# A change to a kernel

A Trainium2 kernel in raw Bass. Each change is traced through the code before it is run; then its result is given, and at the end why.

## The inputs

The reference program's inputs, by name, type and shape:

~~~text
x: float32 [32, 32, 256]
itok_B_0_7: int32 [32]
fside_8xS_0: float32 [8, 32]
L0_cond_weights: float32 [8, 32, 32]
L0_attn_W_qkv: float32 [256, 768]
L0_attn_b_qkv: float32 [768]
L0_attn_W_out: float32 [256, 256]
L0_attn_b_out: float32 [256]
L0_cond2_Wg: float32 [256, 1024]
L0_cond2_Wu: float32 [256, 1024]
L0_cond2_Wd: float32 [1024, 256]
L0_cond2_Ag: float32 [8, 256, 16]
L0_cond2_Bg: float32 [8, 16, 1024]
L0_cond2_Au: float32 [8, 256, 16]
L0_cond2_Bu: float32 [8, 16, 1024]
L0_cond2_Ad: float32 [8, 1024, 16]
L0_cond2_Bd: float32 [8, 16, 256]
L0_ffn_W1: float32 [1024, 256]
L0_ffn_W2: float32 [256, 1024]
L0_ffn_W3: float32 [1024, 256]
~~~

## The kernel

This version passes the check below. Parts that the changes do not touch are left out, as marked.

~~~python
from contextlib import ExitStack
import numpy as np
import concourse.bass as bass
from concourse import mybir
F32 = mybir.dt.float32
F32R = mybir.dt.float32r
BF16 = mybir.dt.bfloat16
I32 = mybir.dt.int32
ALU = mybir.AluOpType
ACT = mybir.ActivationFunctionType
AX = mybir.AxisListType
P = 128
B, T, D = 32, 32, 256
TOK = B * T
HALVES = 2
NG = TOK // P
HT = TOK // HALVES
BH = B // HALVES
SLOTS = P // T
GROUPS = BH // SLOTS
DC = D // P
NH, DH = 16, 16
PAIRS = P // (2 * DH)
QUADS = PAIRS // 2
QR = P // QUADS
TILES_S = DC * QUADS
N, R = 8, 16
H = 1024
HC = H // P
SCALE = 1.0 / DH
MASKED = -1e30
C_CAUSAL = 0
C_NROW = C_CAUSAL + T
C_NCOL = C_NROW + N
C_PCOL = C_NCOL + 1
C_PAR = C_PCOL + 1
C_FOUR = C_PAR + 2
C_SLOT = C_FOUR + 4
C_COND = C_SLOT + SLOTS
C_FSIDE = C_COND + T * N
C_BIAS = C_FSIDE + T
C_END = C_BIAS + 4 * DC
B_Q, B_K, B_V, B_O = (C_BIAS + i * DC for i in range(4))
W_Q, W_K, W_V, W_OUT, W_A, W_GU = 0, 1, 2, 3, 4, 5
W_D0 = W_GU + HC
W_AD, W_D1, W_BD = W_D0 + 1, W_D0 + 2, W_D0 + 3
W_F = W_BD + 1
BATCHES = W_F + HC
COLS = ([DC * DC * P] * 5 + [(DC + 1) * 2 * P] * HC + [HC * P] * 3 + [DC * P] + [DC * 2 * P] * HC)
RING = 6144
STAGES = 3
STAGE_COLS = max(COLS)
STARTS = [sum(COLS[:i]) for i in range(BATCHES)]
def ring_places():
    places, live, at = [], [], 0
    for n, cols in enumerate(COLS):
        if at + cols > RING:
            at = 0
        need = max([m + 1 for m, lo, hi in live if lo < at + cols and at < hi], default=0)
        live = [(m, lo, hi) for m, lo, hi in live if m + 1 > need] + [(n, at, at + cols)]
        places.append((at, need))
        at += cols
    return places
PLACES = ring_places()
WARM_UP = 12
def psum_tiles():
    names = [("xc", s, c) for s in range(HALVES) for c in range(DC)]
    def qkv(s):
        return [(name, s, m) for m in range(DC) for name in ("q", "k")] + [
            ("v", s, j) for j in range(GROUPS // 2)]
    def scores(s):
        return [("s", s, i) for i in range(TILES_S)]
    names += qkv(0) + [("fold", 0, j) for j in range(4)] + scores(0) + qkv(1) + scores(1)
    names += [("y", s, i) for s in range(HALVES) for i in range(SLOTS)]
    names += [("o", s, m) for s in range(HALVES) for m in range(DC)]
    names += [("z", s, a) for s in range(HALVES) for a in range(2)]
    names += [(a, s, m) for m in range(HC) for a in ("gate", "up") for s in range(HALVES)]
    names += [(a, s, 0) for a in ("d0", "zd", "d1") for s in range(HALVES)]
    names += [(a, s, m) for m in range(HC) for a in ("f1", "f3") for s in range(HALVES)]
    names += [("w2", s, m) for m in range(DC) for s in range(HALVES)]
    return {name: (n % 8, n // 8) for n, name in enumerate(names)}
TILES = psum_tiles()
LAST_USE = ([("q", 1, 1), ("k", 1, 1), ("v", 1, 1), ("o", 1, 1), ("z", 1, 1)]
            + [("up", 1, m) for m in range(HC)] + [("zd", 1, 0)] * 2 + [("d1", 1, 0)] * 2
            + [("f3", 1, m) for m in range(HC)])
GATED = [(name, s, m) for name in ("up", "f3") for m in range(HC) for s in range(HALVES)]
PRODUCTS = ([("z", s, a) for s in range(HALVES) for a in range(2)] + GATED[:2 * HC]
            + [("zd", s, 0) for s in range(HALVES)] + GATED[2 * HC:])
def build(nc, index, first, x_slots, w_stream, matrices, w2_t, x_feat, out):
    with ExitStack() as ctx:
        def sb(name, shape, dt=F32):
            return ctx.enter_context(nc.sbuf_tensor(name, shape, dt))
        def sem(name):
            return ctx.enter_context(nc.semaphore(name))
        const = sb("const", [P, C_END])
        matrix = sb("matrix", [P, 2 * P])
        index_i = sb("index_i", [P, NG + B], I32)
# ... lines 98 to 107 left out
        k_bias = sb("k_bias", [P, DC, 4])
# ... lines 109 to 114 left out
        raw = sb("raw", [P, STAGES, STAGE_COLS])
        tmp_a = sb("tmp_a", [P, 4, HT])
        tmp_b = sb("tmp_b", [P, 4, HT])
        w_hi = sb("w_hi", [P, RING], F32R)
        w_lo = sb("w_lo", [P, RING], F32R)
# ... lines 120 to 122 left out
        act_lo = sb("act_lo", [P, DC, TOK], F32R)
        aux_hi = sb("aux_hi", [P, DC, TOK], F32R)
        aux_lo = sb("aux_lo", [P, DC, TOK], F32R)
        with ExitStack() as early:
            def eb(name, shape, dt=F32):
                return early.enter_context(nc.sbuf_tensor(name, shape, dt))
            q_t = eb("q_t", [P, DC, TOK])
            k_x = eb("k_x", [P, HALVES, DC, BH, 4, T])
            v_tok = eb("v_tok", [P, NG, D])
            prob = eb("prob", [P, HALVES, TILES_S, 16, T])
        h_hi = sb("h_hi", [P, HC, TOK], F32R)
        h_lo = sb("h_lo", [P, HC, TOK], F32R)
        flat_t = k_x[:, 0].rearrange("p c b e t -> p (c b e t)")
        prob_t = flat_t.rearrange("p (s i r q) -> p s i r q", s=HALVES, i=TILES_S, q=T)
        x_slot = flat_t[:, 0:2048].rearrange("p (g d) -> p g d", d=D)
        cond_prod = flat_t[:, 2048:4096].rearrange("p (g d n) -> p g d n", d=T, n=N)
        cond_all = const[:, C_COND:C_COND + T * N].rearrange("p (d n) -> p d n", n=N)
        fside = const[0:N, C_FSIDE:C_FSIDE + T]
        cond_blk = prob[:, 1, 0:2].rearrange("p i r k -> p (i r k)").rearrange("p (g j d) -> p g j d", j=SLOTS, d=T)
        fb_hi, fb_lo = (w[0:N, RING - TOK:RING].rearrange("p (b d) -> p b d", d=T) for w in (w_hi, w_lo))
        idx_slot = index_f[:, 0:NG]
        idx_row = index_f[:, NG:NG + B]
        parity = const[:, C_PAR:C_PAR + 2]
        four = const[:, C_FOUR:C_FOUR + 4]
        banks = [ctx.enter_context(nc.psum_tensor(f"bank{i}", [P, HT], F32)) for i in range(8)]
        index_loaded = sem("index_loaded")
        const_loaded = sem("const_loaded")
        matrix_loaded = sem("matrix_loaded")
        x_loaded = [sem(f"x_loaded{s}") for s in range(HALVES)]
        resid_loaded = sem("resid_loaded")
# ... lines 153 to 171 left out
        adapter_made = sem("adapter_made")
        k_bias_made = sem("k_bias_made")
        w2_raw_hi = sem("w2_raw_hi")
        w2_raw_split = sem("w2_raw_split")
# ... lines 176 to 178 left out
        w2_split = sem("w2_split")
        max_made = sem("max_made")
        exp_made = sem("exp_made")
        sum_made = sem("sum_made")
        inv_made = sem("inv_made")
        normed = sem("normed")
        prob_t_made = sem("prob_t_made")
        y_even = sem("y_even")
        y_hi_made = sem("y_hi_made")
        y_split = sem("y_split")
        x1_hi_made = sem("x1_hi_made")
        x1_split = sem("x1_split")
        prod_hi_made = sem("prod_hi_made")
        prod_split = sem("prod_split")
# ... lines 193 to 195 left out
        Z, GU, ZD, FF = 0, 4, 4 + 2 * HC, 6 + 2 * HC
        LAST = FF + 2 * HC
        def tile(name, s, m):
            return banks[TILES[name, s, m][0]]
        def wait_full(eng, name, s, m):
            bank, before = TILES[name, s, m]
            eng.wait_ge(bank_full[bank], before + 1)
        def full(ins, name, s, m):
            ins.then_inc(bank_full[TILES[name, s, m][0]], 1)
        def free(ins, name, s, m):
            ins.then_inc(bank_free[TILES[name, s, m][0]], 1)
        def wait_read(eng, name, s, m):
            bank, before = TILES[name, s, m]
            eng.wait_ge(bank_free[bank], before + 1)
        def half(s):
            return slice(s * HT, (s + 1) * HT)
        def by_slot(s, j):
            return q_t[:, :, half(s)].rearrange("p c (g j t) -> p j c g t", g=GROUPS, j=SLOTS)[:, j]
        def f32(ap):
            return ap.bitcast(F32)
        block = ctx.enter_context(nc.Block())
        @block.sync
        def _(sp):
            sp.dma_start(index_i[:, :], index).then_inc(index_loaded, 16)
            sp.dma_start(const[:, :], first).then_inc(const_loaded, 16)
            def load_weights(n):
                if n >= STAGES:
                    sp.wait_ge(w_lo_made, n - STAGES + 1)
                sp.dma_start(raw[:, n % STAGES, 0:COLS[n]], w_stream[:, STARTS[n]:STARTS[n] + COLS[n]])\
                  .then_inc(raw_loaded[n % STAGES], 16)
# ... lines 226 to 239 left out
        def _(pe):
            def claim(name, s, m):
                bank, before = TILES[name, s, m]
                if before:
                    pe.wait_ge(bank_free[bank], before)
                return banks[bank]
            def weights(n):
                pe.wait_ge(w_lo_made, n + 1)
                at = PLACES[n][0]
                return w_hi[:, at:at + COLS[n]], w_lo[:, at:at + COLS[n]]
            def unit(w, u):
                return w[0][:, u * P:(u + 1) * P], w[1][:, u * P:(u + 1) * P]
            def both(tiles, w, xs, start, stop):
                last = []
                for ps, (x_hi, _) in zip(tiles, xs):
                    pe.matmul(ps[:, :], w[0], x_hi, start=start, stop=False)
                for ps, (_, x_lo) in zip(tiles, xs):
                    pe.matmul(ps[:, :], w[0], x_lo, start=False, stop=False)
                for ps, (x_hi, _) in zip(tiles, xs):
                    last.append(pe.matmul(ps[:, :], w[1], x_hi, start=False, stop=stop))
                return last
            def rows(hi, lo, c, ss=(0, 1)):
                return [(hi[:, c, half(s)], lo[:, c, half(s)]) for s in ss]
# ... lines 263 to 282 left out
            def qkv(s):
                for c in range(DC):
                    wait_read(pe, "xc", s, c)
                for m in range(DC):
                    for name, n in (("q", W_Q), ("k", W_K)):
                        w = weights(n)
                        ps = claim(name, s, m)
                        for c in range(DC):
                            last = both([ps], unit(w, m * DC + c), rows(act_hi, act_lo, c, [s]),
                                        c == 0, c == DC - 1)
                        full(last[0], name, s, m)
                w = weights(W_V)
                for j in range(GROUPS // 2):
                    ps = claim("v", s, j)
                    for g2 in range(2):
                        for c in range(DC):
                            at = s * HT + (2 * j + g2) * P
                            x_hi, x_lo = act_hi[:, c, at:at + P], act_lo[:, c, at:at + P]
                            wv = [a[:, c * D:(c + 1) * D] for a in w]
                            o = ps[:, g2 * D:(g2 + 1) * D]
                            pe.matmul(o, x_hi, wv[0], start=(c == 0), stop=False)
                            pe.matmul(o, x_hi, wv[1], start=False, stop=False)
                            last = pe.matmul(o, x_lo, wv[0], start=False, stop=(c == DC - 1))
                    full(last, "v", s, j)
            def scores(s):
                pe.wait_ge(ident_made, 1)
                pe.wait_ge(causal_made, 1)
                for c in range(DC):
                    tiles = [claim("s", s, QUADS * c + i) for i in range(QUADS)]
                    for ps in tiles:
                        pe.matmul(ps[:, :], ident_bf[:, :], causal_bf[:, :, :], start=True, stop=False,
                                  skip_group_check=True)
                    wait_read(pe, "q", s, c)
                    wait_read(pe, "k", s, c)
                    for i in range(QUADS):
                        q = slice(QR * i, QR * i + QR)
                        for g in range(GROUPS):
                            for j in range(SLOTS):
                                b = g * SLOTS + j
                                end = g == GROUPS - 1 and j == SLOTS - 1
                                last = pe.matmul(tiles[i][32 * j:32 * j + 32, g * 4 * T:(g + 1) * 4 * T],
                                                 q_t[q, c, (s * BH + b) * T:(s * BH + b + 1) * T],
                                                 k_x[q, s, c, b], start=False, stop=end, skip_group_check=True)
                        full(last, "s", s, QUADS * c + i)
            def fold():
                pe.wait_ge(had_made, 1)
                for j in range(4):
                    ps = claim("fold", 0, j)
                    pe.wait_ge(w2_raw_split, j + 1)
                    pe.matmul(ps[:, :], had[:, :], w2_hi[:, 2 * j:2 * j + 2, :], start=True, stop=False)
                    full(pe.matmul(ps[:, :], had[:, :], w2_lo[:, 2 * j:2 * j + 2, :], start=False, stop=True),
                         "fold", 0, j)
            def values(s):
                tiles = [claim("y", s, j) for j in range(SLOTS)]
                for j in range(GROUPS // 2):
                    wait_read(pe, "v", s, j)
                for c in range(DC):
                    pe.wait_ge(prob_t_made, TILES_S * s + QUADS * (c + 1))
                    for g in range(GROUPS):
                        for j in range(SLOTS):
                            rows_ = slice(32 * j, 32 * j + 32)
                            for i in range(PAIRS):
                                o = tiles[j][32 * i:32 * i + 32, :].rearrange(
                                    "p (h c g t) -> p c g h t", h=2, c=DC, g=GROUPS)[:, c, g]
                                r = g * 4 + i % 2 * 2
                                last = pe.matmul(o, v_tok[rows_, s * GROUPS + g, c * P + 32 * i:c * P + 32 * i + 32],
                                                 prob_t[rows_, s, QUADS * c + i // 2, r:r + 2], start=True,
                                                 stop=True, skip_group_check=True)
                            if c == DC - 1 and g == GROUPS - 1:
                                full(last, "y", s, j)
            def project(s):
                w = weights(W_OUT)
                for m in range(DC):
                    ps = claim("o", s, m)
                    pe.wait_ge(y_split, DC * (s + 1))
                    for c in range(DC):
                        last = both([ps], unit(w, m * DC + c), rows(aux_hi, aux_lo, c, [s]), c == 0, c == DC - 1)
                    full(last[0], "o", s, m)
            def adapters_in(s):
                w = weights(W_A)
                for a in range(2):
                    ps = claim("z", s, a)
                    pe.wait_ge(x1_split, DC * (s + 1))
                    for c in range(DC):
                        last = both([ps], unit(w, a * DC + c), rows(act_hi, act_lo, c, [s]), c == 0, c == DC - 1)
                    full(last[0], "z", s, a)
            qkv(0)
            fold()
# ... lines 371 to 433 left out
        def _(act):
            for s in range(HALVES):
                act.dma_start(x_slot[:, s * GROUPS:(s + 1) * GROUPS, :],
                              x_slots[:, s * GROUPS:(s + 1) * GROUPS, :]).then_inc(x_loaded[s], 16)
            def split_weights(n):
                act.wait_ge(raw_loaded[n % STAGES], 16 * (n // STAGES + 1))
                at, need = PLACES[n]
                if need:
                    wait_full(act, *LAST_USE[need - 1])
                act.activation(w_hi[:, at:at + COLS[n]], raw[:, n % STAGES, 0:COLS[n]], ACT.Copy)\
                   .then_inc(w_hi_made, 1)
            split_weights(W_Q)
            split_weights(W_K)
            split_weights(W_V)
            for s in range(HALVES):
                for c in range(DC):
                    wait_full(act, "xc", s, c)
                    act.activation(act_hi[:, c, half(s)], tile("xc", s, c)[:, :], ACT.Copy)\
                       .then_inc(xc_hi_made, 1)
            def evacuate_qv(s):
                for m in range(DC):
                    wait_full(act, "q", s, m)
                    free(act.activation(q_t[:, m, half(s)], tile("q", s, m)[:, :], ACT.Identity,
                                        bias=const[:, B_Q + m:B_Q + m + 1]), "q", s, m)
                for j in range(GROUPS // 2):
                    wait_full(act, "v", s, j)
                    g = s * GROUPS + 2 * j
                    free(act.activation(v_tok[:, g:g + 2, :], tile("v", s, j)[:, :].rearrange(
                        "p (g d) -> p g d", g=2), ACT.Copy), "v", s, j)
            def exps(s):
                for i in range(TILES_S):
                    wait_read(act, "s", s, i)
                    act.activation(prob[:, s, i], prob[:, s, i], ACT.Exp, scale=SCALE).then_inc(exp_made, 1)
            for j in range(4):
                act.wait_ge(w2_loaded, 16)
                act.activation(w2_hi[:, 2 * j:2 * j + 2, :].rearrange("p k d -> p (k d)"), tmp_b[:, j, :],
                               ACT.Copy).then_inc(w2_raw_hi, 1)
            evacuate_qv(0)
            for j in range(4):
                wait_full(act, "fold", 0, j)
                free(act.activation(tmp_a[:, j, :], tile("fold", 0, j)[:, :], ACT.Copy), "fold", 0, j)
            split_weights(W_OUT)
            split_weights(W_A)
            exps(0)
            evacuate_qv(1)
            split_weights(W_GU)
            exps(1)
            split_weights(W_GU + 1)
            for j in range(4):
                act.wait_ge(butterfly, 6)
                part = w2_hi[:, 2 * j:2 * j + 2, :].rearrange("p k d -> p (k d)")
                act.activation(part, tmp_b[:, j, :], ACT.Copy).then_inc(w2_hi_made, 1)
            def attention_out(s):
                for j in range(SLOTS):
                    wait_full(act, "y", s, j)
                    ps = tile("y", s, j)[:, :].rearrange("p (h c g t) -> p h c g t", h=2, c=DC, g=GROUPS)
                    act.activation(by_slot(s, j), ps[:, 0], ACT.Copy, scale=parity[:, 0:1])\
                       .then_inc(y_even, 1)
                for c in range(DC):
                    for j in range(SLOTS):
                        wait_read(act, "y", s, j)
                    act.activation(aux_hi[:, c, half(s)], q_t[:, c, half(s)], ACT.Identity,
                                   bias=const[:, B_V + c:B_V + c + 1]).then_inc(y_hi_made, 1)
            attention_out(0)
            attention_out(1)
            for s in range(HALVES):
                for m in range(DC):
                    wait_read(act, "o", s, m)
                    act.activation(act_hi[:, m, half(s)], resid[:, m, half(s)], ACT.Copy)\
                       .then_inc(x1_hi_made, 1)
            def product_hi(n, dst):
                wait_read(act, *PRODUCTS[n])
                act.activation(dst, tmp_b[:, n % 4, :], ACT.Copy).then_inc(prod_hi_made, 1)
            def silu(n, name, s, m):
                if n == 0:
                    act.wait_ge(butterfly, 6)
                if n >= 4:
                    wait_read(act, *GATED[n - 4])
                wait_full(act, name, s, m)
                free(act.activation(tmp_a[:, n % 4, :], tile(name, s, m)[:, :], ACT.Silu), name, s, m)
            for n in range(4):
                product_hi(Z + n, aux_hi[:, n % 2, half(n // 2)])
            split_weights(W_GU + 2)
            for m in range(HC):
                for s in range(HALVES):
# ... lines 519 to 539 left out
        def _(dve):
# ... lines 541 to 550 left out
            for s in range(HALVES):
                g = slice(s * GROUPS, (s + 1) * GROUPS)
                dve.wait_ge(setup, 2)
                dve.tensor_tensor(cond_prod[:, g], cond_all.unsqueeze(1).to_broadcast([P, GROUPS, T, N]),
                                  onehot_slot[:, g, :].unsqueeze(2).to_broadcast([P, GROUPS, T, N]),
                                  ALU.mult).then_inc(prod_cond, 1)
                dve.wait_ge(prod_cond, s + 1)
                dve.tensor_reduce(cond_sel[:, g], cond_prod[:, g], AX.X, ALU.add).then_inc(sel_made, 1)
                dve.wait_ge(sel_made, s + 1)
                dve.tensor_tensor(cond_blk[:, g], cond_sel[:, g].unsqueeze(2)
                                  .to_broadcast([P, GROUPS, SLOTS, T]),
                                  const[:, C_SLOT:C_SLOT + SLOTS].unsqueeze(1).unsqueeze(3)
                                  .to_broadcast([P, GROUPS, SLOTS, T]), ALU.mult).then_inc(blk_made, 1)
            dve.tensor_scalar(adapter_mask[:, :], idx_row, const[:, C_NCOL:C_NCOL + 1], None,
                              ALU.is_equal).then_inc(adapter_made, 1)
            dve.tensor_tensor(k_bias[:, :, :], const[:, B_K:B_K + DC].unsqueeze(2).to_broadcast([P, DC, 4]),
                              four.unsqueeze(1).to_broadcast([P, DC, 4]), ALU.mult).then_inc(k_bias_made, 1)
            dve.tensor_copy(causal_bf[:, :, :], const[:, C_CAUSAL:C_CAUSAL + T].unsqueeze(1)
                            .to_broadcast([P, 16, T])).then_inc(causal_made, 1)
            dve.wait_ge(matrix_loaded, 16)
            dve.tensor_copy(had[:, :], matrix[:, 0:P]).then_inc(had_made, 1)
            dve.tensor_copy(ident_bf[:, :], matrix[:, P:2 * P]).then_inc(ident_made, 1)
            for s in range(HALVES):
                for c in range(DC):
                    dve.wait_ge(xc_hi_made, DC * s + c + 1)
                    free(dve.tensor_tensor(act_lo[:, c, half(s)], tile("xc", s, c)[:, :],
                                           f32(act_hi[:, c, half(s)]), ALU.subtract), "xc", s, c)
            def keys(s):
                dve.wait_ge(k_bias_made, 1)
                for m in range(DC):
                    wait_full(dve, "k", s, m)
                    ps = tile("k", s, m)[:, :].rearrange("p (b t) -> p b t", t=T)
                    for e in range(4):
                        last = dve.tensor_scalar(k_x[:, s, m, :, e], ps, four[:, e:e + 1],
                                                 k_bias[:, m, e:e + 1], ALU.mult, ALU.add)
                    free(last, "k", s, m)
            def maxima(s):
                for i in range(TILES_S):
                    n = TILES_S * s + i
                    wait_full(dve, "s", s, i)
                    ps = tile("s", s, i)[:, :].rearrange("p (r k) -> p r k", k=T)
                    dve.tensor_reduce(row_max[:, s, i, :], ps, AX.X, ALU.max).then_inc(max_made, 1)
                    dve.wait_ge(max_made, n + 1)
                    free(dve.tensor_tensor(prob[:, s, i], ps, row_max[:, s, i, :].unsqueeze(2)
                                           .to_broadcast([P, 16, T]), ALU.subtract), "s", s, i)
            def normalise(s):
                for i in range(TILES_S):
                    n = TILES_S * s + i
                    dve.wait_ge(exp_made, n + 1)
                    dve.tensor_reduce(row_sum[:, s, i, :], prob[:, s, i], AX.X, ALU.add).then_inc(sum_made, 1)
                    dve.wait_ge(sum_made, n + 1)
                    dve.reciprocal(row_inv[:, s, i, :], row_sum[:, s, i, :]).then_inc(inv_made, 1)
            def turn(s):
                for i in range(TILES_S):
                    dve.wait_ge(normed, TILES_S * s + i + 1)
                    dve.transpose(prob_t[:, s, i].rearrange("p r k -> p (r k)"),
                                  prob[:, s, i].rearrange("p r k -> p (r k)")).then_inc(prob_t_made, 1)
            keys(0)
            maxima(0)
            keys(1)
            normalise(0)
            turn(0)
            maxima(1)
            normalise(1)
            turn(1)
            for s in range(HALVES):
                for j in range(SLOTS):
                    dve.wait_ge(y_even, SLOTS * s + j + 1)
                    ps = tile("y", s, j)[:, :].rearrange("p (h c g t) -> p h c g t", h=2, c=DC, g=GROUPS)
                    for c in range(DC):
                        y = by_slot(s, j)[:, c]
                        last = dve.scalar_tensor_tensor(out=y, in0=ps[:, 1, c], scalar=parity[:, 1:2], in1=y,
                                                        op0=ALU.mult, op1=ALU.add)
                    free(last, "y", s, j)
                for c in range(DC):
                    dve.wait_ge(y_hi_made, DC * s + c + 1)
                    dve.scalar_tensor_tensor(out=aux_lo[:, c, half(s)], in0=q_t[:, c, half(s)],
                                             scalar=const[:, B_V + c:B_V + c + 1],
                                             in1=f32(aux_hi[:, c, half(s)]), op0=ALU.add,
                                             op1=ALU.subtract).then_inc(y_split, 1)
            def first_residual(s):
                for m in range(DC):
                    wait_full(dve, "o", s, m)
                    free(dve.scalar_tensor_tensor(out=resid[:, m, half(s)], in0=tile("o", s, m)[:, :],
                                                  scalar=const[:, B_O + m:B_O + m + 1],
                                                  in1=resid[:, m, half(s)], op0=ALU.add, op1=ALU.add), "o", s, m)
                for m in range(DC):
                    dve.wait_ge(x1_hi_made, DC * s + m + 1)
                    dve.tensor_tensor(act_lo[:, m, half(s)], resid[:, m, half(s)],
                                      f32(act_hi[:, m, half(s)]), ALU.subtract).then_inc(x1_split, 1)
            dve.wait_ge(resid_loaded, 16)
            first_residual(0)
            first_residual(1)
            def slot_free(n):
                if n >= 8:
                    dve.wait_ge(prod_split, n - 7)
            def mask_adapters(n, name, s, m):
                slot_free(n)
                wait_full(dve, name, s, m)
                free(dve.tensor_tensor(tmp_b[:, n % 4, :].rearrange("p (b t) -> p b t", t=T),
                                       tile(name, s, m)[:, :].rearrange("p (b t) -> p b t", t=T),
                                       adapter_mask[:, s * BH:(s + 1) * BH].unsqueeze(2)
                                       .to_broadcast([P, BH, T]), ALU.mult), name, s, m)
            def gated(n, silus, gate, name, s, m):
                slot_free(n)
                wait_read(dve, gate, s, m)
                wait_full(dve, name, s, m)
                free(dve.tensor_tensor(tmp_b[:, n % 4, :], tile(name, s, m)[:, :], tmp_a[:, silus % 4, :],
                                       ALU.mult), name, s, m)
# ... lines 660 to 683 left out
            for m in range(DC):
                for s in range(HALVES):
# ... lines 686 to 688 left out
                    dve.tensor_tensor(tmp_b[:, n % 4, :], tile("w2", s, m)[:, :], resid[:, m, half(s)],
                                      ALU.add).then_inc(out_made, 1)
        @block.gpsimd
        def _(pool):
            def weights_lo(n):
                at = PLACES[n][0]
                pool.wait_ge(w_hi_made, n + 1)
                pool.tensor_tensor(w_lo[:, at:at + COLS[n]], raw[:, n % STAGES, 0:COLS[n]],
                                   f32(w_hi[:, at:at + COLS[n]]), ALU.subtract).then_inc(w_lo_made, 1)
            pool.memset(f32(ones[:, :]), 1.0).then_inc(ones_made, 1)
            pool.wait_ge(const_loaded, 16)
# ... lines 700 to 703 left out
            for part, fb in ((f32(fs_hi[:, :]), fb_hi), (fs_lo[:, :], fb_lo)):
                if fb is fb_lo:
                    pool.wait_ge(fs_split, 2)
                pool.tensor_tensor(fb, onehot_n[0:N, :].unsqueeze(2).to_broadcast([N, B, T]),
                                   part.unsqueeze(1).to_broadcast([N, B, T]), ALU.mult).then_inc(fbias_made, 1)
            weights_lo(W_Q)
            weights_lo(W_K)
            weights_lo(W_V)
            for j in range(4):
                pool.wait_ge(w2_raw_hi, j + 1)
                hi, lo = (t[:, 2 * j:2 * j + 2, :].rearrange("p k d -> p (k d)") for t in (w2_hi, w2_lo))
                pool.tensor_tensor(lo, tmp_b[:, j, :], f32(hi), ALU.subtract).then_inc(w2_raw_split, 1)
            weights_lo(W_OUT)
            weights_lo(W_A)
            for j in range(4):
                wait_read(pool, "fold", 0, j)
            for stage in range(3):
                src, dst = (tmp_a, tmp_b) if stage % 2 == 0 else (tmp_b, tmp_a)
                if stage:
                    pool.wait_ge(butterfly, 2 * stage)
                w = D << stage
                a, b = (t[:, :, :].rearrange("p j n -> p (j n)").rearrange("p (u t w) -> p t u w", t=2, w=w)
                        for t in (src, dst))
                pool.tensor_tensor(b[:, 0], a[:, 0], a[:, 1], ALU.add).then_inc(butterfly, 1)
                pool.tensor_tensor(b[:, 1], a[:, 0], a[:, 1], ALU.subtract).then_inc(butterfly, 1)
            weights_lo(W_GU)
            def normalised(s):
                for i in range(TILES_S):
                    n = TILES_S * s + i
                    pool.wait_ge(inv_made, n + 1)
                    pool.tensor_tensor(prob[:, s, i], prob[:, s, i], row_inv[:, s, i, :].unsqueeze(2)
                                       .to_broadcast([P, 16, T]), ALU.mult).then_inc(normed, 1)
            normalised(0)
            normalised(1)
            weights_lo(W_GU + 1)
            for j in range(4):
                pool.wait_ge(w2_hi_made, j + 1)
                hi, lo = (t[:, 2 * j:2 * j + 2, :].rearrange("p k d -> p (k d)") for t in (w2_hi, w2_lo))
                pool.tensor_tensor(lo, tmp_b[:, j, :], f32(hi), ALU.subtract).then_inc(w2_split, 1)
            def product_lo(n, hi, lo):
                pool.wait_ge(prod_hi_made, n + 1)
                pool.tensor_tensor(lo, tmp_b[:, n % 4, :], f32(hi), ALU.subtract).then_inc(prod_split, 1)
            weights_lo(W_GU + 2)
            for m in range(HC):
                weights_lo(W_GU + m + 3)
                for s in range(HALVES):
                    product_lo(GU + 2 * m + s, h_hi[:, m, half(s)], h_lo[:, m, half(s)])
            for s in range(HALVES):
                product_lo(ZD + s, aux_hi[:, 0, half(s)], aux_lo[:, 0, half(s)])
            weights_lo(W_GU + HC + 3)
            for m in range(HC):
                weights_lo(W_F + m)
                if m:
                    for s in range(HALVES):
                        product_lo(FF + 2 * m - 2 + s, h_hi[:, m - 1, half(s)], h_lo[:, m - 1, half(s)])
            for s in range(HALVES):
                product_lo(FF + 2 * HC - 2 + s, h_hi[:, HC - 1, half(s)], h_lo[:, HC - 1, half(s)])
def first_array(cond_w, fside, b_qkv, b_out):
    p = np.arange(P)
    f = np.zeros((P, C_END), np.float32)
    f[:, C_CAUSAL:C_CAUSAL + T] = np.where(np.arange(T)[None, :] > (p % T)[:, None], MASKED, 0.0)
    f[:, C_NROW:C_NROW + N] = np.arange(N)
    f[:, C_NCOL] = p // R
    f[:, C_PCOL] = p
    f[:, C_PAR] = (p // DH) % 2 == 0
    f[:, C_PAR + 1] = (p // DH) % 2 == 1
    f[:, C_FOUR:C_FOUR + 4] = (p // DH)[:, None] % 4 == np.arange(4)
    f[:, C_SLOT:C_SLOT + SLOTS] = (p // T)[:, None] == np.arange(SLOTS)
    f[:, C_COND:C_COND + T * N] = np.tile(cond_w.transpose(1, 2, 0).reshape(T, T * N), (SLOTS, 1))
    f[0:N, C_FSIDE:C_FSIDE + T] = fside
    f[:, C_BIAS:] = np.concatenate([b_qkv, b_out]).reshape(4 * DC, P).T
    return f
def shape_matrices():
    p = np.arange(P)
    bits = np.array([[bin(i & j).count("1") for j in p] for i in p])
    return np.concatenate([np.where(bits % 2, -1.0, 1.0) / 32.0, np.eye(P)], axis=1).astype(np.float32)
def pack_weights(w_qkv, w_out, wg, wu, wd, ag, bg, au, bu, ad, bd, w1, w3):
    def k(w, m0, m1):
        return [w[c:c + P, m0:m1] for c in range(0, w.shape[0], P)]
    def flat_a(a):
        return a.transpose(1, 0, 2).reshape(a.shape[1], N * R)
    def flat_b(b):
        return b.reshape(N * R, b.shape[2])
    ag, au, ad, bg, bu, bd = flat_a(ag), flat_a(au), flat_a(ad), flat_b(bg), flat_b(bu), flat_b(bd)
    parts = []
# ... lines 789 to 799 left out
    return np.ascontiguousarray(np.concatenate(parts, axis=1))
def kernel(x, itok_B_0_7, fside_8xS_0, L0_cond_weights, L0_attn_W_qkv, L0_attn_b_qkv, L0_attn_W_out,
# ... lines 802 to 806 left out
    arrays = {
        "index": np.concatenate([np.repeat(index.reshape(NG, SLOTS).T, T, axis=0), np.tile(index, (P, 1))],
# ... lines 809 to 821 left out
    for name in arrays:
        a = arrays[name] = np.ascontiguousarray(arrays[name])
        args.append(nc.dram_tensor(name, a.shape, mybir.dt.from_np(a.dtype), kind="ExternalInput").ap())
    args.append(nc.dram_tensor("out_feat", (D, TOK), F32, kind="ExternalOutput").ap())
# ... lines 826 to 829 left out
~~~

## The check

Each version is built for the chip and then run in the instruction-level simulator with its race detector on. The run must end, and the outputs must be finite and agree with the reference within bounds. A version can fail by a data race, a semaphore race, a deadlock, NaN or inf, wrong values, a read of memory that it has not written, or a refusal by the build. The simulator fills memory that was never written with NaN and refuses most reads of bytes that still belong to an earlier tile. The race detector takes semaphore waits and drains, with what follows from them, as order. Queue order serves between TensorE's matmuls and transposes, except in the row-tile case below; on another engine it does not order a compute instruction's write after an earlier compute instruction's read, whatever the distance. It also counts as data races, when nothing orders them, two engines on one PSUM bank and 32-partition quadrant, reads included; two matmuls from different row tiles of one tiling mode into one bank and quadrant; and two Pool instructions in which different Q7 cores both read or both write the same 16 partitions, the cores being counted from each operand's start partition. A wait on an engine's compute instruction covers its earlier compute instructions. Most reads of SBUF or PSUM bytes last written under another tensor's name are refused, padding included.

## Change 1, to the kernel above

~~~diff
--- before.py
+++ after.py
@@ -24,6 +24,7 @@
 QUADS = PAIRS // 2
 QR = P // QUADS
 TILES_S = DC * QUADS
+TILES_Y = DC * SLOTS // 2
 N, R = 8, 16
 H = 1024
 HC = H // P
@@ -35,7 +36,8 @@
 C_PCOL = C_NCOL + 1
 C_PAR = C_PCOL + 1
 C_FOUR = C_PAR + 2
-C_SLOT = C_FOUR + 4
+C_ODD = C_FOUR + 4
+C_SLOT = C_ODD + 2
 C_COND = C_SLOT + SLOTS
 C_FSIDE = C_COND + T * N
 C_BIAS = C_FSIDE + T
@@ -71,7 +73,7 @@
     def scores(s):
         return [("s", s, i) for i in range(TILES_S)]
     names += qkv(0) + [("fold", 0, j) for j in range(4)] + scores(0) + qkv(1) + scores(1)
-    names += [("y", s, i) for s in range(HALVES) for i in range(SLOTS)]
+    names += [("y", s, i) for s in range(HALVES) for i in range(TILES_Y)]
     names += [("o", s, m) for s in range(HALVES) for m in range(DC)]
     names += [("z", s, a) for s in range(HALVES) for a in range(2)]
     names += [(a, s, m) for m in range(HC) for a in ("gate", "up") for s in range(HALVES)]
@@ -132,8 +134,9 @@
             prob = eb("prob", [P, HALVES, TILES_S, 16, T])
         h_hi = sb("h_hi", [P, HC, TOK], F32R)
         h_lo = sb("h_lo", [P, HC, TOK], F32R)
+        prob_t = k_x[:, :, :, :, :, :].rearrange("p s c b e t -> p s (c b e t)")\
+            .rearrange("p s (i r j q) -> p s i r j q", i=TILES_S, j=2, q=T)
         flat_t = k_x[:, 0].rearrange("p c b e t -> p (c b e t)")
-        prob_t = flat_t.rearrange("p (s i r q) -> p s i r q", s=HALVES, i=TILES_S, q=T)
         x_slot = flat_t[:, 0:2048].rearrange("p (g d) -> p g d", d=D)
         cond_prod = flat_t[:, 2048:4096].rearrange("p (g d n) -> p g d n", d=T, n=N)
         cond_all = const[:, C_COND:C_COND + T * N].rearrange("p (d n) -> p d n", n=N)
@@ -143,6 +146,7 @@
         idx_slot = index_f[:, 0:NG]
         idx_row = index_f[:, NG:NG + B]
         parity = const[:, C_PAR:C_PAR + 2]
+        slot_of_pair = const[:, C_ODD:C_ODD + 2]
         four = const[:, C_FOUR:C_FOUR + 4]
         banks = [ctx.enter_context(nc.psum_tensor(f"bank{i}", [P, HT], F32)) for i in range(8)]
         index_loaded = sem("index_loaded")
@@ -182,7 +186,10 @@
         sum_made = sem("sum_made")
         inv_made = sem("inv_made")
         normed = sem("normed")
+        turned = sem("turned")
+        spread = sem("spread")
         prob_t_made = sem("prob_t_made")
+        keys_first = sem("keys_first")
         y_even = sem("y_even")
         y_hi_made = sem("y_hi_made")
         y_split = sem("y_split")
@@ -209,8 +216,10 @@
             eng.wait_ge(bank_free[bank], before + 1)
         def half(s):
             return slice(s * HT, (s + 1) * HT)
-        def by_slot(s, j):
-            return q_t[:, :, half(s)].rearrange("p c (g j t) -> p j c g t", g=GROUPS, j=SLOTS)[:, j]
+        def y_cols(s, i):
+            return q_t[:, i // 2, half(s)].rearrange("p (g j n) -> p j g n", g=GROUPS, j=SLOTS // 2)[:, i % 2]
+        def y_part(s, i, h):
+            return tile("y", s, i)[:, h * 2 * P:(h + 1) * 2 * P].rearrange("p (g n) -> p g n", g=GROUPS)
         def f32(ap):
             return ap.bitcast(F32)
         block = ctx.enter_context(nc.Block())
@@ -333,23 +342,24 @@
                     full(pe.matmul(ps[:, :], had[:, :], w2_lo[:, 2 * j:2 * j + 2, :], start=False, stop=True),
                          "fold", 0, j)
             def values(s):
-                tiles = [claim("y", s, j) for j in range(SLOTS)]
                 for j in range(GROUPS // 2):
                     wait_read(pe, "v", s, j)
                 for c in range(DC):
+                    tiles = [claim("y", s, 2 * c + i) for i in range(SLOTS // 2)]
                     pe.wait_ge(prob_t_made, TILES_S * s + QUADS * (c + 1))
                     for g in range(GROUPS):
-                        for j in range(SLOTS):
-                            rows_ = slice(32 * j, 32 * j + 32)
+                        for jp in range(SLOTS // 2):
+                            rows_ = slice(64 * jp, 64 * jp + 64)
                             for i in range(PAIRS):
-                                o = tiles[j][32 * i:32 * i + 32, :].rearrange(
-                                    "p (h c g t) -> p c g h t", h=2, c=DC, g=GROUPS)[:, c, g]
-                                r = g * 4 + i % 2 * 2
+                                o = tiles[jp][32 * i:32 * i + 32, :].rearrange(
+                                    "p (h g n) -> p g h n", h=2, g=GROUPS)[:, g]
+                                at = g * 4 + i % 2 * 2
                                 last = pe.matmul(o, v_tok[rows_, s * GROUPS + g, c * P + 32 * i:c * P + 32 * i + 32],
-                                                 prob_t[rows_, s, QUADS * c + i // 2, r:r + 2], start=True,
-                                                 stop=True, skip_group_check=True)
-                            if c == DC - 1 and g == GROUPS - 1:
-                                full(last, "y", s, j)
+                                                 prob_t[rows_, s, QUADS * c + i // 2, at:at + 2].rearrange(
+                                                     "p r j q -> p r (j q)"), start=True, stop=True,
+                                                 skip_group_check=True)
+                            if g == GROUPS - 1:
+                                full(last, "y", s, 2 * c + jp)
             def project(s):
                 w = weights(W_OUT)
                 for m in range(DC):
@@ -451,10 +461,16 @@
                     act.activation(act_hi[:, c, half(s)], tile("xc", s, c)[:, :], ACT.Copy)\
                        .then_inc(xc_hi_made, 1)
             def evacuate_qv(s):
+                act.wait_ge(k_bias_made, 1)
                 for m in range(DC):
                     wait_full(act, "q", s, m)
                     free(act.activation(q_t[:, m, half(s)], tile("q", s, m)[:, :], ACT.Identity,
                                         bias=const[:, B_Q + m:B_Q + m + 1]), "q", s, m)
+                    wait_full(act, "k", s, m)
+                    for e in range(2):
+                        act.activation(k_x[:, s, m, :, e], tile("k", s, m)[:, :].rearrange(
+                            "p (b t) -> p b t", t=T), ACT.Identity, scale=four[:, e:e + 1],
+                            bias=k_bias[:, m, e:e + 1]).then_inc(keys_first, 1)
                 for j in range(GROUPS // 2):
                     wait_full(act, "v", s, j)
                     g = s * GROUPS + 2 * j
@@ -464,6 +480,15 @@
                 for i in range(TILES_S):
                     wait_read(act, "s", s, i)
                     act.activation(prob[:, s, i], prob[:, s, i], ACT.Exp, scale=SCALE).then_inc(exp_made, 1)
+            def spread_slots(s):
+                for i in range(TILES_S):
+                    n = TILES_S * s + i
+                    act.wait_ge(turned, n + 1)
+                    act.activation(prob_t[:, s, i, :, 1], prob_t[:, s, i, :, 0], ACT.Copy,
+                                   scale=slot_of_pair[:, 1:2]).then_inc(spread, 1)
+                    act.wait_ge(spread, n + 1)
+                    act.activation(prob_t[:, s, i, :, 0], prob_t[:, s, i, :, 0], ACT.Copy,
+                                   scale=slot_of_pair[:, 0:1]).then_inc(prob_t_made, 1)
             for j in range(4):
                 act.wait_ge(w2_loaded, 16)
                 act.activation(w2_hi[:, 2 * j:2 * j + 2, :].rearrange("p k d -> p (k d)"), tmp_b[:, j, :],
@@ -476,26 +501,30 @@
             split_weights(W_A)
             exps(0)
             evacuate_qv(1)
+            spread_slots(0)
+            exps(1)
             split_weights(W_GU)
-            exps(1)
+            def even_heads(s):
+                for i in range(TILES_Y):
+                    wait_full(act, "y", s, i)
+                    act.activation(y_cols(s, i), y_part(s, i, 0), ACT.Copy, scale=parity[:, 0:1])\
+                       .then_inc(y_even, 1)
+            def attention_hi(s):
+                for c in range(DC):
+                    for i in range(2):
+                        wait_read(act, "y", s, 2 * c + i)
+                    act.activation(aux_hi[:, c, half(s)], q_t[:, c, half(s)], ACT.Identity,
+                                   bias=const[:, B_V + c:B_V + c + 1]).then_inc(y_hi_made, 1)
+            even_heads(0)
+            spread_slots(1)
             split_weights(W_GU + 1)
+            attention_hi(0)
+            even_heads(1)
+            attention_hi(1)
             for j in range(4):
                 act.wait_ge(butterfly, 6)
                 part = w2_hi[:, 2 * j:2 * j + 2, :].rearrange("p k d -> p (k d)")
                 act.activation(part, tmp_b[:, j, :], ACT.Copy).then_inc(w2_hi_made, 1)
-            def attention_out(s):
-                for j in range(SLOTS):
-                    wait_full(act, "y", s, j)
-                    ps = tile("y", s, j)[:, :].rearrange("p (h c g t) -> p h c g t", h=2, c=DC, g=GROUPS)
-                    act.activation(by_slot(s, j), ps[:, 0], ACT.Copy, scale=parity[:, 0:1])\
-                       .then_inc(y_even, 1)
-                for c in range(DC):
-                    for j in range(SLOTS):
-                        wait_read(act, "y", s, j)
-                    act.activation(aux_hi[:, c, half(s)], q_t[:, c, half(s)], ACT.Identity,
-                                   bias=const[:, B_V + c:B_V + c + 1]).then_inc(y_hi_made, 1)
-            attention_out(0)
-            attention_out(1)
             for s in range(HALVES):
                 for m in range(DC):
                     wait_read(act, "o", s, m)
@@ -575,15 +604,14 @@
                     dve.wait_ge(xc_hi_made, DC * s + c + 1)
                     free(dve.tensor_tensor(act_lo[:, c, half(s)], tile("xc", s, c)[:, :],
                                            f32(act_hi[:, c, half(s)]), ALU.subtract), "xc", s, c)
-            def keys(s):
+            def keys(s, m):
                 dve.wait_ge(k_bias_made, 1)
-                for m in range(DC):
-                    wait_full(dve, "k", s, m)
-                    ps = tile("k", s, m)[:, :].rearrange("p (b t) -> p b t", t=T)
-                    for e in range(4):
-                        last = dve.tensor_scalar(k_x[:, s, m, :, e], ps, four[:, e:e + 1],
-                                                 k_bias[:, m, e:e + 1], ALU.mult, ALU.add)
-                    free(last, "k", s, m)
+                dve.wait_ge(keys_first, 2 * (DC * s + m) + 2)
+                ps = tile("k", s, m)[:, :].rearrange("p (b t) -> p b t", t=T)
+                for e in range(2, 4):
+                    last = dve.tensor_scalar(k_x[:, s, m, :, e], ps, four[:, e:e + 1],
+                                             k_bias[:, m, e:e + 1], ALU.mult, ALU.add)
+                free(last, "k", s, m)
             def maxima(s):
                 for i in range(TILES_S):
                     n = TILES_S * s + i
@@ -593,35 +621,36 @@
                     dve.wait_ge(max_made, n + 1)
                     free(dve.tensor_tensor(prob[:, s, i], ps, row_max[:, s, i, :].unsqueeze(2)
                                            .to_broadcast([P, 16, T]), ALU.subtract), "s", s, i)
-            def normalise(s):
-                for i in range(TILES_S):
+            def normalise(s, c):
+                for i in range(QUADS * c, QUADS * (c + 1)):
                     n = TILES_S * s + i
                     dve.wait_ge(exp_made, n + 1)
                     dve.tensor_reduce(row_sum[:, s, i, :], prob[:, s, i], AX.X, ALU.add).then_inc(sum_made, 1)
                     dve.wait_ge(sum_made, n + 1)
                     dve.reciprocal(row_inv[:, s, i, :], row_sum[:, s, i, :]).then_inc(inv_made, 1)
             def turn(s):
+                wait_full(dve, "s", s, TILES_S - 1)
                 for i in range(TILES_S):
                     dve.wait_ge(normed, TILES_S * s + i + 1)
-                    dve.transpose(prob_t[:, s, i].rearrange("p r k -> p (r k)"),
-                                  prob[:, s, i].rearrange("p r k -> p (r k)")).then_inc(prob_t_made, 1)
-            keys(0)
+                    dve.transpose(prob_t[:, s, i, :, 0], prob[:, s, i]).then_inc(turned, 1)
+            keys(0, 0)
+            keys(0, 1)
             maxima(0)
-            keys(1)
-            normalise(0)
+            normalise(0, 0)
+            keys(1, 0)
+            normalise(0, 1)
+            keys(1, 1)
             turn(0)
             maxima(1)
-            normalise(1)
+            normalise(1, 0)
+            normalise(1, 1)
             turn(1)
             for s in range(HALVES):
-                for j in range(SLOTS):
-                    dve.wait_ge(y_even, SLOTS * s + j + 1)
-                    ps = tile("y", s, j)[:, :].rearrange("p (h c g t) -> p h c g t", h=2, c=DC, g=GROUPS)
-                    for c in range(DC):
-                        y = by_slot(s, j)[:, c]
-                        last = dve.scalar_tensor_tensor(out=y, in0=ps[:, 1, c], scalar=parity[:, 1:2], in1=y,
-                                                        op0=ALU.mult, op1=ALU.add)
-                    free(last, "y", s, j)
+                for i in range(TILES_Y):
+                    dve.wait_ge(y_even, TILES_Y * s + i + 1)
+                    free(dve.scalar_tensor_tensor(out=y_cols(s, i), in0=y_part(s, i, 1),
+                                                  scalar=parity[:, 1:2], in1=y_cols(s, i),
+                                                  op0=ALU.mult, op1=ALU.add), "y", s, i)
                 for c in range(DC):
                     dve.wait_ge(y_hi_made, DC * s + c + 1)
                     dve.scalar_tensor_tensor(out=aux_lo[:, c, half(s)], in0=q_t[:, c, half(s)],
@@ -717,7 +746,7 @@
             weights_lo(W_A)
             for j in range(4):
                 wait_read(pool, "fold", 0, j)
-            for stage in range(3):
+            def butterflies(stage):
                 src, dst = (tmp_a, tmp_b) if stage % 2 == 0 else (tmp_b, tmp_a)
                 if stage:
                     pool.wait_ge(butterfly, 2 * stage)
@@ -726,15 +755,18 @@
                         for t in (src, dst))
                 pool.tensor_tensor(b[:, 0], a[:, 0], a[:, 1], ALU.add).then_inc(butterfly, 1)
                 pool.tensor_tensor(b[:, 1], a[:, 0], a[:, 1], ALU.subtract).then_inc(butterfly, 1)
-            weights_lo(W_GU)
             def normalised(s):
                 for i in range(TILES_S):
                     n = TILES_S * s + i
                     pool.wait_ge(inv_made, n + 1)
                     pool.tensor_tensor(prob[:, s, i], prob[:, s, i], row_inv[:, s, i, :].unsqueeze(2)
                                        .to_broadcast([P, 16, T]), ALU.mult).then_inc(normed, 1)
+            butterflies(0)
             normalised(0)
+            butterflies(1)
+            butterflies(2)
             normalised(1)
+            weights_lo(W_GU)
             weights_lo(W_GU + 1)
             for j in range(4):
                 pool.wait_ge(w2_hi_made, j + 1)
@@ -768,6 +800,7 @@
     f[:, C_PAR] = (p // DH) % 2 == 0
     f[:, C_PAR + 1] = (p // DH) % 2 == 1
     f[:, C_FOUR:C_FOUR + 4] = (p // DH)[:, None] % 4 == np.arange(4)
+    f[:, C_ODD:C_ODD + 2] = (p // T)[:, None] % 2 == np.arange(2)
     f[:, C_SLOT:C_SLOT + SLOTS] = (p // T)[:, None] == np.arange(SLOTS)
     f[:, C_COND:C_COND + T * N] = np.tile(cond_w.transpose(1, 2, 0).reshape(T, T * N), (SLOTS, 1))
     f[0:N, C_FSIDE:C_FSIDE + T] = fside
~~~

### Trace

1. Hunks, in order.
- `TILES_Y` = 4; `C_ODD` adds two `const` columns; y tiles stay four per half.
- `prob_t` becomes `[p, s, 4, 16, 2, 32]` over all of `k_x[:, s]`; `slot_of_pair` is new.
- New semaphores `turned`, `spread`, `keys_first`; `y_cols`, `y_part` replace `by_slot`.
- `values`: two 64-row tiles, claims per `c`.
- ScalarE writes keys e=0,1, adds `spread_slots`, reorders its queue.
- VectorE: `keys(s, m)`, `normalise(s, c)`, `turn` with a new wait and strided output, new y merge.
- Pool: butterflies interleaved; `weights_lo(W_GU)` later.
- `first_array` fills `C_ODD`.

2. Banks (index mod 8). xc 0–3. q00 4, k00 5, q01 6, k01 7, v00 0, v01 1. fold 2–5. s0: 6,7,0,1. q10 2, k10 3, q11 4, k11 5, v10 6, v11 7. s1: 0–3. y0: 4–7, y1: 0–3. The numbering is unchanged, and each of these tiles still gets one `full` and one `free`.

3. Keys. Do two engines meet on a k bank? ScalarE waits `wait_full(act, "k", s, m)` and increments `keys_first` twice. VectorE waits 2, 4, 6, 8 for (0,0), (0,1), (1,0), (1,1). Those counts mean both ScalarE reads are complete, and they carry the full wait. The VectorE `free` then covers all four writes for `wait_read(pe, "k", s, c)`. ScalarE reads `k_bias` behind `wait_ge(k_bias_made, 1)`.

4. ScalarE now writes `k_x[:, 0]`, which holds `x_slot` (0:2048, m=0) and `cond_prod` (2048:4096, m=1). Are the earlier readers finished? `cond_prod` is read by VectorE reduces issued before the `k_bias` instruction, so the `k_bias_made` wait covers them. `qkv(0)` only waits for xc(0,·), but ScalarE itself ran `wait_full(act, "xc", s, c)` for both halves earlier, which orders the xc matmuls. Those matmuls are left out.

5. `turn(s)` overwrites `k_x[:, s]`, read by `scores(s)`. `wait_full(dve, "s", s, 3)` names the last scores matmul. The Trainium skill, "TensorE: Matmul & The Clock Gate", states that matmuls finish in program order. `maxima(s)` also waited on all four s tiles. The semaphore cannot overshoot, since bank 1 refills only after VectorE's free. At `turn(1)`, `bank_full[3]` ≥ 4 may already be 4; y13 comes later. Half 1 now lives in `k_x[:, 1]`, apart from `values(0)`'s reads.

6. Transpose operands. Output `prob_t[:, s, i, :, 0]` is `[128, 16, 32]` with row step 64; input is `[128, 16, 32]`. Each row is one 32×32 block per quadrant, SBUF to SBUF, both dimensions multiples of 32. Size: 4·16·2·32 = 4096 = 2·16·4·32 elements per half. Whether the builder takes a three-dimensional strided output, the Trainium skill does not say.

7. `spread_slots`. n=0: wait `turned` ≥1, write j=1 from j=0 times `[slot odd]`, wait `spread` ≥1, scale j=0 in place by `[slot even]`. n=7: waits 8 and 8. The `spread` wait closes the write after read on j=0, and `prob_t_made` covers both writes. The old key bytes at j=1 were written before `scores(s)`, reached through `turned`. All sources are finite probabilities, under the name `k_x`.

8. Values, arithmetic. Partition p = slot·32 + key. For jp=0, rows 0–63 hold slots 0,1. Column j=0 is nonzero only for slot 0, j=1 only for slot 1, so column (h, j, q) gives slot 2jp+j. Moving size is 2·64 = 128. Output `(h g n)` has n = 64, shape `[32, 2, 64]`. `y_cols(s, i)` takes c = i//2, pair i%2, columns g·128 + pair·64 + n, which is token (g, slot 2·pair+j, t). Tile index 2c+jp matches. `y_part` takes columns h·256.., `(g n)` = 4×64. Parity picks the head as before. Every matmul has `start=True, stop=True`, so cleared bits lose nothing.

9. Row tiles and banks. jp=0 writes `tiles[0]` from row tile 0, jp=1 writes `tiles[1]` from row tile 64: y0 c=0 banks 4,5; c=1 banks 6,7. No bank receives two row tiles within `values`. Earlier writers are ordered by `claim`. With K=64, M=32 the shape equals that of `scores`. `full` fires at g=3 on each tile's last matmul. `prob_t_made` waits are 2, 4, 6, 8.

10. y evacuation. ScalarE reads h=0 after full; VectorE waits `y_even` ≥ 4s+i+1, then reads h=1 with one PSUM input and frees. `attention_hi` waits both frees of chunk c, covering all 512 columns of `q_t[:, c, half(s)]`. The write into `q_t` follows `scores(s)` through y full, given `values(s)` depends on `turn(s)`.

11. Deadlock? The PE order after `fold()` is left out; tile order gives scores0, qkv1, scores1, values0, values1, project.
- ScalarE `evacuate_qv(0)`; VectorE keys(0,·); scores0 claims 6,7,0,1, all freed. maxima0, exps0.
- Pool reaches `normalised(0)` after `weights_lo(W_A)` and fold frees, all before exps0 on ScalarE.
- VectorE normalise(0,0), then keys(1,0) needs `keys_first` 6: q10, k10 claim banks 2,3, freed by fold evacuation. keys(1,1) needs 8: banks 4,5, likewise. v1x need 6,7 from maxima0.
- turn0 needs `normed` 4, hence `inv_made` 4, issued earlier. spread0 follows. scores1 needs keys(1,·), done. maxima1, exps1.
- `split_weights(W_GU)`: places are 0, 512, 1024, 1536, 2048, then 2560 and 3328; W_GU+2 at 4096. `need` is 0. Staging slot 5%3 needs `w_lo_made` ≥3, slot 6%3 ≥4; both are met.
- even_heads0 needs values0: banks 4–7 freed by q11, k11, v10, v11. spread1 needs turn1, needing Pool `normalised(1)`, after butterflies that wait only on themselves.
- attention_hi0 needs VectorE's y0 frees, which follow turn1. even_heads1 needs banks 0–3 from maxima1 and spread1. No cycle forms. `weights_lo(5)`, `(6)` need splits that precede the w2 copies.

12. Pool reorder. `w_lo_made` still counts 1..7 in batch order. `butterflies(1)` waits 2, `(2)` waits 4. `normalised` touches `prob` and `row_inv`, starting at partition 0, apart from `tmp_a`/`tmp_b`.

13. The moved w2 copies. ScalarE reads `tmp_b[:, j]` after `attention_hi(1)`, and Pool reads it after `w2_hi_made`. The next writer of `tmp_b` is `mask_adapters(n…)`, and `slot_free` waits only for n ≥ 8. What orders those reads before the write? Path: z full ← `x1_split` ← `x1_hi_made`, incremented by ScalarE after the w2 copies. ScalarE's reads are therefore covered. Pool's `w2_split` reads are not: before the change ScalarE's copies came earlier but Pool's reads still had no printed link to VectorE. `weights(W_A)` waits `w_lo_made` ≥5, before them. `weights_lo(W_GU+2)` comes after them but PE waits for it only at gate m=2. So the passing version needs a `w2_split` wait in the omitted lines 660–683 or 371–433. Can such a wait now close a cycle? `w2_split` needs `w2_hi_made`, after `attention_hi(1)`, which needs only VectorE's y1 frees, printed before line 660. A PE wait placed before `values(1)` would hang; that order is left out.

14. Space. `const` grows 8 bytes per partition; nothing else is allocated.

15. Weighing. No printed line shows a race, overshoot or cycle, and the index mapping holds. The riskiest new access is the in-place reuse of `k_x[:, s]` as `prob_t`, closed by `wait_full(dve, "s", s, TILES_S - 1)` and `act.wait_ge(spread, n + 1)`. Remaining doubt lies in the strided transpose output and the omitted `w2_split` wait. The forecast is a pass.

Verdict before the run: it passes the check (chance of passing: 77 in 100).

### Result

The version passed the check.

## Why change 1 passed

A near version failed with a data race:

~~~text
PsumBankConflict: PSUM bank conflict (core 0): PE WRITE(bank4) and the earlier PE WRITE(bank4) both use PSUM bank 4, partitions 0-31, and nothing orders them: the earlier instruction is PE instruction #277 and engine PE is only synchronized with PE instructions through #208. PSUM collision: two Tensor Engine matmuls from different row tiles (stationary operands at SBUF partitions 0 and 64, tiling mode 64x32) write the same PSUM bank quadrant (partitions 0-31 and 0-31) without ordering. The PE array runs different row tiles of one tiling mode concurrently; on trn2 this is NRT error 1004 (PSUM_COLLISION) at 4 or more fp32 columns per matmul and silently wrong sums at 1-2 columns.
[cut]
~~~

From that version to this one (the hunks that bear on the fault; 5 others are left out):

~~~diff
--- before.py
+++ after.py
@@ -351,6 +352,6 @@
                             rows_ = slice(64 * jp, 64 * jp + 64)
                             for i in range(PAIRS):
-                                o = tiles[g // 2][32 * i:32 * i + 32, :].rearrange(
-                                    "p (h g u n) -> p g u h n", h=2, g=2, u=2)[:, g % 2, jp]
+                                o = tiles[jp][32 * i:32 * i + 32, :].rearrange(
+                                    "p (h g n) -> p g h n", h=2, g=GROUPS)[:, g]
                                 at = g * 4 + i % 2 * 2
                                 last = pe.matmul(o, v_tok[rows_, s * GROUPS + g, c * P + 32 * i:c * P + 32 * i + 32],
@@ -358,6 +359,6 @@
                                                      "p r j q -> p r (j q)"), start=True, stop=True,
                                                  skip_group_check=True)
-                        if g % 2:
-                            full(last, "y", s, 2 * c + g // 2)
+                            if g == GROUPS - 1:
+                                full(last, "y", s, 2 * c + jp)
             def project(s):
                 w = weights(W_OUT)
~~~

The weakest place was the new `values`, where `rows_ = slice(64 * jp, 64 * jp + 64)` makes two row tiles, with stationary operands at partitions 0 and 64. For each `(g, i)` both row tiles write output partitions `32 * i:32 * i + 32`, so the choice of bank decides the case.

The rule is in the message and in the Trainium skill, "PSUM — Partial Sum Buffer": two TensorE writes from different row tiles of one tiling mode into one bank and quadrant collide, and queue order does not separate them.

The near version chose the bank by `tiles[g // 2]` and only the columns by `jp`. With s=0, c=0, g=0, both `jp` values wrote tile ("y", 0, 0), which is name 28 of `psum_tiles`, bank 4. The message names bank 4, partitions 0-31, operands at partitions 0 and 64 and tiling mode 64x32. Partitions 0-31 fix `i = 0`, and the operand partitions fix `jp` 0 and 1.

This version writes `o = tiles[jp][32 * i:32 * i + 32, :]`, so bank 4 receives only row tile 0 and bank 5 only row tile 64. The original kernel was protected the same way by `tiles[j]`. The simulator pass settles nothing about the chip.

The trace in hindsight. Step 9 decided it: each row tile has its own bank, 4,5 then 6,7 for half 0.

Step 13 says "ScalarE's reads are therefore covered" through z full. For half 0, `x1_split` ≥ 2 reaches `x1_hi_made` 2, issued after the w2 copies, so that holds. Step 5 is false where it says the semaphore cannot overshoot: VectorE frees bank 1 in `maxima(0)`, before `turn(0)`, so in tile order `scores(1)` can refill it and raise `bank_full[1]` from 3 to 4 first. This does no harm, because the wait is `wait_ge` and `maxima(0)` has already waited on that tile.

Steps 4 and 11 rested on the left-out PE order. Step 13's `w2_split` wait was a guess about omitted lines and remains unseen. The pass settles that the build accepts the strided transpose output of step 6, and that the simulator found no cycle or race on `tmp_b`.

To carry over. When a change regroups matmuls by the start partition of their operands, check that the PSUM tile is indexed by the row tile, so that two row tiles of one tiling mode never write one bank and quadrant without a wait.
